# A change to a kernel

A Trainium2 kernel in raw Bass. Each change is traced through the code before it is run; then its result is given, and at the end why.

## The inputs

From the reference program:

~~~python
kernel_name = 'mk_adj_preln_d4_adj_r2_d5c449'
~~~

The reference program's inputs, by name, type and shape:

~~~text
x: float32 [8192, 64]
adj: float32 [8192, 8192]
L0_gnn_u: float32 [8192, 64]
L1_gnn_W: float32 [64, 128]
L2_gnn_t: float32 [1]
L3_gnn_W0: float32 [64, 64]
L3_gnn_b0: float32 [64]
L3_gnn_W1: float32 [64, 64]
L3_gnn_b1: float32 [64]
L3_gnn_W2: float32 [64, 64]
L3_gnn_b2: float32 [64]
~~~

## The kernel

This version passes the check below. Lines that stand in the diff are not repeated here, as marked.

~~~python
from contextlib import ExitStack
import concourse.bass as bass
from concourse import mybir
P = 128
N = 8192
D = 64
TILES = N // P
# ... lines 8 to 25 stand in the diff
    return BLOCKS * BLOCKS + (s - 2) * (BLOCKS * (BLOCKS + 1) // 2) + r * (r + 1) // 2
def squares_before(s, r):
# ... lines 28 to 34 stand in the diff
def place(eng, s, r):
    return r if s % 2 else in_register(eng, BLOCKS - 1 - r, BLOCKS - 1)
def row_blocks(eng, row):
    row(0, 0)
    with eng.Fori(0, BLOCKS // 2 - 1) as i:
# ... lines 40 to 265 stand in the diff
            def begin():
                dve.sem_clear(step)
                count[0] = 0
            def link(ins):
                count[0] += 1
                ins.then_inc(step, 1)
# ... lines 272 to 284 stand in the diff
                link(nc.vector.tensor_tensor(nt[:, :], nt[:, :], var[:, :], ALU.mult))
                link(nc.vector.tensor_scalar(nt[:, :], nt[:, :], -0.5, 1.5, ALU.mult, ALU.add))
                link(nc.vector.tensor_tensor(rstd[:, :], r0[:, :], nt[:, :], ALU.mult))
                if keep is None:
                    nc.vector.scalar_tensor_tensor(hb, xc[:, :, :], 0.0, wide(rstd), ALU.max,
                                                   ALU.mult).then_inc(h_ready, 1)
                    return
# ... lines 292 to 380 stand in the diff
    from concourse.bass_utils import run_bass_kernel_spmd
    def rows_on_partitions(a):
        return np.ascontiguousarray(np.asarray(a).reshape(TILES, P, D).transpose(1, 0, 2))
    weights = [(L3_gnn_W0, L3_gnn_b0), (L3_gnn_W1, L3_gnn_b1), (L3_gnn_W2, L3_gnn_b2)]
    arrays = {
        "x_in": rows_on_partitions(x),
# ... lines 387 to 393 stand in the diff
    }
    nc = bacc.Bacc("TRN2", target_bir_lowering=False, num_devices=1)
    aps = [nc.dram_tensor(name, a.shape, mybir.dt.from_np(a.dtype), kind="ExternalInput").ap()
           for name, a in arrays.items()]
    out = nc.dram_tensor("out", (P, TILES, D), F32, kind="ExternalOutput").ap()
    build(nc, *aps, out)
    r = run_bass_kernel_spmd(nc, [arrays], core_ids=[0])
    return np.ascontiguousarray(r.results[0]["out"].transpose(1, 0, 2)).reshape(N, D)
~~~

## The check

Each version is built for the chip and then run in the instruction-level simulator with its race detector on. The run must end, and the outputs must be finite and agree with the reference within bounds. A version can fail by a data race, a semaphore race, a deadlock, NaN or inf, wrong values, a read of memory that it has not written, or a refusal by the build. The simulator fills memory that was never written with NaN and refuses most reads of bytes that still belong to an earlier tile.

## Change 1, to the kernel above

~~~diff
--- before.py
+++ after.py
@@ -8,18 +8,23 @@
 BT = 8
 BLOCK = BT * P
 BLOCKS = N // BLOCK
+ST = 4
+CHUNK = 512
 PASSES = 6
-DEG_PASS, RELU_PASS, OUTER_PASS = 1, 2, 3
-SQUARED_FROM = 4
 LINEAR = {2: 0, 4: 1, 5: 2, 6: 3}
-HW = 2 * D + 2
+NORM = {1: 0, 2: 1, 3: 2}
+DIRECT = (3, 7)
+SPLIT = [k for k in range(BT) if k not in DIRECT]
 KEEP_FROM = 0.1
 KEEP_SCALE = 1.0 / 0.9
 EPS = 1e-5
+TURN_H_AT, PE_AT = 0, 2
+TAKE_AT, MIDDLE_AT, END_AT = 3, 4, 5
 ALU = mybir.AluOpType
 ACT = mybir.ActivationFunctionType
 AX = mybir.AxisListType.X
 F32 = mybir.dt.float32
+F32R = mybir.dt.float32r
 def bodies_before(s, r):
     if s == 1:
         return BLOCKS * r
@@ -28,7 +33,11 @@
     if s == 3:
         return r * (r - 1) // 2
     return BLOCKS * (BLOCKS - 1) // 2 + (s - 4) * (BLOCKS * (BLOCKS + 1) // 2) + r * (r + 1) // 2
-def in_register(eng, value, top):
+def square_splits_before(s, r):
+    return (s - 4) * (BLOCKS * (BLOCKS + 1) // 2) + r * (r + 1) // 2
+def static(r):
+    return isinstance(r, int)
+def in_register(eng, value, top=1 << 14):
     if static(value):
         return value
     return eng.snap(eng.to_reg(value), donate=True, min_val=0, max_val=top)
@@ -40,226 +49,344 @@
         row(eng.snap(2 * i + 1), 1)
         row(eng.snap(2 * i + 2), 0)
     row(BLOCKS - 1, 1)
-def static(r):
-    return isinstance(r, int)
+class Body:
+    def __init__(self, s, g, b, c, rb, jb, j, paired, corner):
+        self.s, self.rb, self.jb, self.j, self.paired, self.corner = s, rb, jb, j, paired, corner
+        self.loaded = g
+        self.squared = b
+        self.split = c
+def bodies(eng, s, r, run):
+    g = bodies_before(s, r)
+    b = squares_before(s, r) if s >= 3 else 0
+    c = square_splits_before(s, r) if s >= 4 else 0
+    g, b, c = [v if static(v) else eng.snap(v) for v in (g, b, c)]
+    rb = place(eng, s, r)
+    run(Body(s, g, b, c, rb, rb, r, False, True))
+    if s == 1 and not (static(r) and r == BLOCKS - 1):
+        with eng.Fori(r + 1, BLOCKS) as j:
+            run(Body(s, (BLOCKS - 1) * r + j, 0, 0, rb, j, j, False, False))
+    if not (static(r) and r == 0):
+        with eng.Fori(0, r) as j:
+            jb = place(eng, s, j)
+            run(Body(s, (BLOCKS - 1) * r + BLOCKS + j if s == 1 else g + 1 + j,
+                     b + j if s == 3 else b + 1 + j, c + 1 + j, rb, jb, j, s < PASSES, False))
+def half(s):
+    return slice(0, D) if s % 2 else slice(D, 2 * D)
 def build(nc, x_d, adj_d, u_d, w2_d, wl_d, eye_d, out_d):
     with ExitStack() as ctx:
-        def sb(name, shape):
-            return ctx.enter_context(nc.sbuf_tensor(name, shape, F32))
-        def ps(name, shape):
-            return ctx.enter_context(nc.psum_tensor(name, shape, F32))
+        def sb(name, shape, dt=F32):
+            return ctx.enter_context(nc.sbuf_tensor(name, shape, dt))
         def sem(name):
             return ctx.enter_context(nc.semaphore(name))
         adj = sb("adj", [P, BT, BLOCK])
-        sq = sb("sq", [P, BT, BLOCK])
-        h = sb("h", [P, TILES, HW])
+        hi = sb("hi", [P, BT, BLOCK], F32R)
+        lo = sb("lo", [P, BT, BLOCK], F32R)
+        h = sb("h", [P, TILES, 2 * D])
         x = sb("x", [P, TILES, D])
-        partial = sb("partial", [P, TILES, D])
-        rdeg = sb("rdeg", [P, TILES])
-        cat = sb("cat", [P, BT, 2 * D])
-        ycat = sb("ycat", [P, BT, 2 * D])
+        partial = sb("partial", [P, N])
+        stat_two = sb("stat_two", [P, ST, 2, P], F32R)
+        stat_one = sb("stat_one", [P, ST, 2, P], F32R)
+        stat_raw = sb("stat_raw", [P, ST, P])
+        tall = sb("tall", [P, BLOCK])
         lhs = sb("lhs", [P, BLOCK])
         w2 = sb("w2", [P, D])
         wl = sb("wl", [D + 1, 3, D])
         eye = sb("eye", [P, P])
+        ones = sb("ones", [P, P], F32R)
+        zeros = sb("zeros", [P, P], F32R)
         xc = sb("xc", [P, BT, D])
         xsq = sb("xsq", [P, BT, D])
-        rsum = sb("rsum", [P, BT])
-        mneg = sb("mneg", [P, BT])
-        vsum = sb("vsum", [P, BT])
-        var = sb("var", [P, BT])
-        std = sb("std", [P, BT])
-        r0 = sb("r0", [P, BT])
-        nt = sb("nt", [P, BT])
-        rstd = sb("rstd", [P, BT])
-        epsc = sb("epsc", [P, 1])
-        acc = ps("acc", [P, 4 * 512])
-        turned = ps("turned", [P, BLOCK])
-        lin = ps("lin", [P, BT * D])
+        degree_sum = lhs[0:D, :]
+        rsum, mneg, vsum, var, std, r0, nt, rstd = [
+            sb(name, [P, BT]) for name in ("rsum", "mneg", "vsum", "var", "std", "r0", "nt", "rstd")]
+        ps = ctx.enter_context(nc.psum_tensor("ps", [P, 8 * CHUNK], F32))
+        acc = [ps[:, 0:BLOCK], ps[:, BLOCK:2 * BLOCK]]
+        one_acc, two_acc = acc
+        degree = ps[:, 2 * BLOCK:3 * BLOCK]
+        lin = ps[:, 2 * BLOCK:2 * BLOCK + CHUNK]
+        turned = ps[:, 3 * BLOCK:4 * BLOCK]
         adj_loaded = [sem(f"adj_loaded{k}") for k in range(BT)]
         x_loaded = sem("x_loaded")
         u_loaded = sem("u_loaded")
         weights_loaded = sem("weights_loaded")
-        adj_used = sem("adj_used")
+        used = sem("used")
+        copied = sem("copied")
+        split = sem("split")
         squared = sem("squared")
-        sq_used = sem("sq_used")
-        consts_set = sem("consts_set")
-        acc_read = sem("acc_read")
-        h_ready = sem("h_ready")
-        y_ready = sem("y_ready")
-        y_turned = sem("y_turned")
+        square_hi = sem("square_hi")
+        square_split = sem("square_split")
+        staged = sem("staged")
+        stage_step = sem("stage_step")
+        acc_taken_act = sem("acc_taken_act")
+        acc_taken_dve = sem("acc_taken_dve")
+        tall_half = sem("tall_half")
+        tall_ready = sem("tall_ready")
+        h_copied = sem("h_copied")
+        h_turned = sem("h_turned")
+        tall_turned = sem("tall_turned")
         lhs_ready = sem("lhs_ready")
         lin_done = sem("lin_done")
+        h_ready = sem("h_ready")
         var_ready = sem("var_ready")
         std_ready = sem("std_ready")
         step = sem("step")
         out_ready = sem("out_ready")
         stored = sem("stored")
-        h_two = [h[:, :, c * D:(c + 1) * D] for c in range(2)]
-        def acc_tiles(s, parity):
-            if s == DEG_PASS:
-                return acc[:, :].rearrange("p (t c) -> p t c", t=BT)
-            return acc[:, parity * 1024:(parity + 1) * 1024].rearrange("p (t c) -> p t c", t=BT)
+        def row_done(s, r):
+            return BT * bodies_before(s, r + 1) + BT
+        def cols(rb):
+            return bass.ds(rb * BLOCK, BLOCK)
+        def before(s, r):
+            if static(r) and r == 0:
+                return (s - 1, BLOCKS - 1, 1)
+            return (s, r - 1, None)
         block = ctx.enter_context(nc.Block())
         @block.sync
         def _(sp):
-            def load(s, g, b, rb, jb):
+            def load(o):
                 for k in range(BT):
-                    tile = in_register(sp, rb * TILES + jb * BT + k, BLOCKS * TILES - 1)
-                    squares = in_register(sp, BT * b + k + 1, 1 << 14)
-                    if s <= 4:
-                        sp.wait_ge(adj_used, BT * g + k + 1 if s <= 3 else BT * bodies_before(4, 0) + k + 1)
-                    if s >= 3:
-                        sp.wait_ge(squared, squares)
+                    tile = in_register(sp, o.rb * TILES + o.jb * BT + k, BLOCKS * TILES - 1)
+                    free = BT * o.loaded + k + 1
+                    if o.s <= 2:
+                        sp.wait_ge(split, free)
+                    elif o.s == 3 or o.s == 4 and static(o.j) and o.j == 0 and o.corner or k in DIRECT:
+                        sp.wait_ge(used, free)
+                    else:
+                        sp.wait_ge(square_split, len(SPLIT) * o.split + SPLIT.index(k) + 1)
                     sp.dma_start(adj[:, k, :], adj_d[tile]).then_inc(adj_loaded[k], 16)
             for s in range(1, PASSES + 1):
-                def row(r, parity, s=s):
-                    g = bodies_before(s, r)
-                    b = squares_before(s, r) if s >= 3 else 0
-                    g = g if static(r) else sp.snap(g)
-                    b = b if static(b) else sp.snap(b)
-                    rb = place(sp, s, r)
-                    load(s, g, b, rb, rb)
-                    if s == 1 and not (static(r) and r == BLOCKS - 1):
-                        with sp.Fori(r + 1, BLOCKS) as j:
-                            load(s, (BLOCKS - 1) * r + j, 0, rb, j)
-                    if not (static(r) and r == 0):
-                        with sp.Fori(0, r) as j:
-                            load(s, (BLOCKS - 1) * r + BLOCKS + j if s == 1 else g + 1 + j, b + j if s == 3 else b + 1 + j,
-                                 rb, place(sp, s, j))
-                row_blocks(sp, row)
+                row_blocks(sp, lambda r, parity, s=s: bodies(sp, s, r, load))
+        @block.gpsimd
+        def _(pool):
+            def stage(o):
+                s, own = o.s, half(o.s)
+                pool.sem_clear(stage_step)
+                if s == 1 and not o.paired:
+                    if static(o.rb) and o.rb == 0:
+                        pool.wait_ge(h_ready, o.j + 1)
+                elif o.corner and static(o.j) and o.j == 0:
+                    pool.wait_ge(h_ready, BLOCKS * s)
+                elif o.paired:
+                    pool.wait_ge(h_ready, BLOCKS * s + o.j + 1)
+                steps = 0
+                for k in range(BT):
+                    pool.wait_ge(used, BT * o.loaded + BT - ST + k + 1)
+                    tile = h[:, bass.ds(o.jb * BT + k, 1), :].rearrange("p a c -> p (a c)")
+                    if s >= 4 and k in DIRECT:
+                        nc.gpsimd.tensor_copy(stat_raw[:, k % ST, :] if o.paired else stat_raw[:, k % ST, own],
+                                              tile if o.paired else tile[:, own]).then_inc(staged, 1)
+                        continue
+                    if s == 3:
+                        src, a, b = tile[:, own], stat_two[:, k % ST, 0, 0:D], stat_two[:, k % ST, 0, D:2 * D]
+                    elif o.paired:
+                        src, a, b = tile, stat_two[:, k % ST, 0, :], stat_two[:, k % ST, 1, :]
+                    else:
+                        src, a, b = tile[:, own], stat_one[:, k % ST, 0, own], stat_one[:, k % ST, 1, own]
+                    nc.gpsimd.tensor_copy(a, src).then_inc(stage_step, 1)
+                    steps += 1
+                    if s == 3 and o.paired:
+                        nc.gpsimd.tensor_copy(stat_raw[:, k % ST, :], tile).then_inc(stage_step, 1)
+                        steps += 1
+                    pool.wait_ge(stage_step, steps)
+                    nc.gpsimd.tensor_tensor(b, src, a.bitcast(F32), ALU.subtract).then_inc(staged, 1)
+            def fill(half_tiles, value):
+                nc.gpsimd.memset(half_tiles.bitcast(F32), value).then_inc(stage_step, 1)
+            for s in range(1, PASSES + 1):
+                if s in (1, 2, 5, 6):
+                    pool.sem_clear(stage_step)
+                    other = half(s + 1)
+                    if s > 1:
+                        pool.wait_ge(used, row_done(s - 1, BLOCKS - 1))
+                    fill(stat_one[:, :, 0, other], 1.0 if s == 1 else 0.0)
+                    fill(stat_one[:, :, 1, other], 0.0)
+                    pool.wait_ge(stage_step, 2)
+                row_blocks(pool, lambda r, parity, s=s: bodies(pool, s, r, stage))
+            for r in range(BLOCKS):
+                rb = place(pool, PASSES, r)
+                pool.wait_ge(out_ready, r + 1)
+                pool.dma_start(out_d[:, rb * BT:rb * BT + BT, :], x[:, rb * BT:rb * BT + BT, :]).then_inc(stored, 16)
+            pool.wait_ge(stored, 16 * BLOCKS)
         @block.tensor
         def _(pe):
-            def body(s, g, b, jb, parity, corner, single):
-                tiles = acc_tiles(s, parity)
-                own, nxt = s % 2, (s + 1) % 2
+            def products(out, st, k, moving, start=False):
+                for m in moving:
+                    for c in range(0, BLOCK, CHUNK):
+                        last = nc.tensor.matmul(out[:, c:c + CHUNK], st, m[:, k, c:c + CHUNK], start=start, stop=False,
+                                                skip_group_check=True)
+                    start = False
+                return last
+            def clear(out, whole):
+                for c in range(0, BLOCK, P if whole else CHUNK):
+                    nc.tensor.matmul(out[:, c:c + P], zeros[:, :], zeros[:, :], start=c % CHUNK == 0, stop=False,
+                                     skip_group_check=True)
+            def multiply(o, parity, steps):
+                s, own = o.s, half(o.s)
                 for k in range(BT):
-                    jt = jb * BT + k
-                    off = jt * HW
-                    hflat = h[:, :, :].rearrange("p t c -> p (t c)")
-                    raw = s <= 3
-                    start = corner is not None and k == 0
-                    if raw:
-                        pe.wait_ge(adj_loaded[k], 16 * g + 16)
-                        if single:
-                            lo, n = own * D, D
-                        elif s < 3:
-                            lo, n = 0, 2 * D
+                    pe.wait_ge(staged, BT * o.loaded + k + 1)
+                    start = o.corner and k == 0
+                    if s <= 3:
+                        pe.wait_ge(split, BT * o.loaded + BT + k + 1)
+                    elif k in DIRECT:
+                        pe.wait_ge(squared, BT * o.squared + k + 1)
+                    else:
+                        pe.wait_ge(square_split, len(SPLIT) * o.split + len(SPLIT) + SPLIT.index(k) + 1)
+                    if s == 3:
+                        last = products(one_acc, stat_two[:, k % ST, 0, :], k, (hi, lo), start)
+                        if o.paired:
+                            pe.wait_ge(squared, BT * o.squared + k + 1)
+                            last = products(two_acc, stat_raw[:, k % ST, :], k, (adj,))
+                    elif s >= 4 and k in DIRECT:
+                        if o.paired:
+                            last = products(acc[parity], stat_raw[:, k % ST, :], k, (adj,))
                         else:
-                            lo, n = own * D, D
-                        if s == DEG_PASS:
-                            n = n + 1
-                        for t in range(BT):
-                            last = nc.tensor.matmul(
-                                tiles[:, t, lo:lo + n], adj[:, k, t * P:(t + 1) * P], hflat[:, bass.ds(off + lo, n)],
-                                start=start and t % (2 if s == 1 else 4) == 0, stop=False, skip_group_check=True)
-                        last.then_inc(adj_used, 1)
-                    if s > 3 or (s == 3 and not single):
-                        pe.wait_ge(squared, BT * b + BT + k + 1)
-                        if s == 3:
-                            lo, n = nxt * D, D
-                        elif single:
-                            lo, n = own * D, D
-                        else:
-                            lo, n = 0, 2 * D
-                        for t in range(BT):
-                            last = nc.tensor.matmul(
-                                tiles[:, t, lo:lo + n], sq[:, k, t * P:(t + 1) * P], hflat[:, bass.ds(off + lo, n)],
-                                start=start and t % 4 == 0, stop=False, skip_group_check=True)
-                        last.then_inc(sq_used, 1)
-                    if corner and k == BT // 2 - 1:
-                        corner[0]()
-                    if corner and k == BT - 1:
-                        corner[1]()
-            def turn(s, n):
-                src = cat if s == RELU_PASS else ycat
-                pe.wait_ge(y_ready, n + 1)
+                            last = products(acc[parity][own, :], stat_raw[:, k % ST, own], k, (adj,))
+                    else:
+                        out = acc[parity] if s > 1 else two_acc if o.paired else one_acc
+                        st = stat_two if o.paired else stat_one
+                        products(out, st[:, k % ST, 0, :], k, (hi, lo), start)
+                        last = products(out, st[:, k % ST, 1, :], k, (hi,))
+                        if s == 1 and o.paired:
+                            last = products(degree, ones[:, :], k, (hi, lo))
+                    last.then_inc(used, 1)
+                    for do in steps.get(k, ()):
+                        do()
+            def turn_h(r):
+                pe.wait_ge(h_copied, r + 1)
+                if not (static(r) and r == 0):
+                    pe.wait_ge(tall_half, BLOCKS + r)
                 for t in range(BT):
-                    last = nc.tensor.transpose(turned[:, t * P:(t + 1) * P], src[:, t, :], eye[:, :])
-                last.then_inc(y_turned, 1)
-            def linear(s, n):
-                k = P if s == RELU_PASS else D + 1
-                w = w2[:, :] if s == RELU_PASS else wl[:, LINEAR[s] - 1, :]
-                pe.wait_ge(lhs_ready, n + 1)
+                    last = nc.tensor.transpose(turned[:, t * P:(t + 1) * P], lhs[:, t * P:(t + 1) * P], eye[:, :])
+                last.then_inc(h_turned, 1)
+            def turn_sums(s, r):
+                if s == 1:
+                    pe.wait_ge(tall_ready, r + 1)
+                else:
+                    pe.wait_ge(acc_taken_dve, 2 * BLOCKS + r + 1)
+                    pe.wait_ge(tall_half, 2 * BLOCKS + r + 1)
                 for t in range(BT):
-                    last = nc.tensor.matmul(lin[:, t * D:(t + 1) * D], lhs[0:k, t * P:(t + 1) * P], w[0:k, :],
-                                            start=True, stop=True)
+                    last = nc.tensor.transpose(turned[:, t * P:(t + 1) * P], tall[:, t * P:(t + 1) * P], eye[:, :])
+                last.then_inc(tall_turned, 1)
+            def linear(s, r):
+                w = w2[:, :] if s == 2 else wl[:, LINEAR[s] - 1, :]
+                src = tall[:, :] if s == 2 else lhs[0:D + 1, :]
+                if s > 2:
+                    pe.wait_ge(acc_taken_dve, BLOCKS * (s - 1) + r + 1)
+                else:
+                    pe.wait_ge(lhs_ready, r + 1)
+                    pe.wait_ge(tall_half, BLOCKS + r + 1)
+                for t in range(BT):
+                    last = nc.tensor.matmul(lin[:, t * D:(t + 1) * D], src[:, t * P:(t + 1) * P], w, start=True, stop=True)
                 last.then_inc(lin_done, 1)
-            pe.wait_ge(consts_set, 1)
+            def steps_behind(s, r):
+                if s in (1, 3):
+                    return {PE_AT: [lambda: turn_sums(s, r)]}
+                if s == 2:
+                    return {TURN_H_AT: [lambda: turn_h(r)], PE_AT: [lambda: linear(s, r)]}
+                return {PE_AT: [lambda: linear(s, r)]}
+            pe.wait_ge(used, BT)
+            pe.wait_ge(split, BT)
             pe.wait_ge(weights_loaded, 48)
-            nothing = (lambda: None, lambda: None)
             for s in range(1, PASSES + 1):
                 def row(r, parity, s=s):
                     first = static(r) and r == 0
-                    g = bodies_before(s, r)
-                    b = squares_before(s, r) if s >= 3 else 0
-                    g = g if static(r) else pe.snap(g)
-                    b = b if static(b) else pe.snap(b)
-                    rb = place(pe, s, r)
-                    done = BLOCKS * (s - 1) + r
-                    if first:
-                        pe.wait_ge(h_ready, BLOCKS * (s - 1) + (1 if s == 1 else BLOCKS))
-                    if s == 1 and not first or s == 2 and first:
-                        pe.wait_ge(acc_read, done)
-                    elif s == PASSES and not first:
-                        pe.wait_ge(y_ready, LINEAR[s] * BLOCKS + r - 1)
-                    elif s > 1:
-                        pe.wait_ge(acc_read, done - 1)
-                    steps = nothing
-                    if s in LINEAR and not first:
-                        n = LINEAR[s] * BLOCKS + r - 1
-                        steps = (lambda: turn(s, n), lambda: linear(s, n))
-                    body(s, g, b, rb, parity, steps, True)
-                    if s == 1 and not (static(r) and r == BLOCKS - 1):
-                        with pe.Fori(r + 1, BLOCKS) as j:
-                            if first:
-                                pe.wait_ge(h_ready, j + 1)
-                            body(s, (BLOCKS - 1) * r + j, 0, j, parity, None, True)
-                    if not first:
-                        with pe.Fori(0, r) as j:
-                            jb = place(pe, s, j)
-                            if s < PASSES:
-                                pe.wait_ge(h_ready, BLOCKS * s + j + 1)
-                            body(s, (BLOCKS - 1) * r + BLOCKS + j if s == 1 else g + 1 + j, b + j if s == 3 else b + 1 + j,
-                                 jb, parity, None, s == PASSES)
+                    rows = BLOCKS * (s - 1) + r
+                    if s > 1 or not first:
+                        ago = 0 if s in (1, 3) or first else 1
+                        pe.wait_ge(acc_taken_dve, rows - ago)
+                        if s not in (2, 3, PASSES) or first and s != 3:
+                            pe.wait_ge(acc_taken_act, rows - ago - (BLOCKS if s > 2 else 0))
+                        elif s == 3 and not first:
+                            pe.wait_ge(acc_taken_act, BLOCKS + r)
+                    if s in (1, 3):
+                        clear(two_acc, first)
+                    if s == 1:
+                        clear(degree, first)
+                    behind = {} if first else steps_behind(*before(s, r)[:2])
+                    bodies(pe, s, r, lambda o: multiply(o, parity, behind if o.corner else {}))
                 row_blocks(pe, row)
-                if s in LINEAR:
-                    turn(s, LINEAR[s] * BLOCKS + BLOCKS - 1)
-                    linear(s, LINEAR[s] * BLOCKS + BLOCKS - 1)
+                for do in [do for _, dos in sorted(steps_behind(s, BLOCKS - 1).items()) for do in dos]:
+                    do()
         @block.scalar
         def _(act):
             act.dma_start(x[:, :, :], x_d).then_inc(x_loaded, 16)
-            act.dma_start(partial[:, :, :], u_d).then_inc(u_loaded, 16)
+            act.dma_start(partial[:, 0:TILES * D].rearrange("p (t d) -> p t d", d=D), u_d).then_inc(u_loaded, 16)
             act.dma_start(w2[:, :], w2_d).then_inc(weights_loaded, 16)
             act.dma_start(wl[:, :, :], wl_d).then_inc(weights_loaded, 16)
             act.dma_start(eye[:, :], eye_d).then_inc(weights_loaded, 16)
             def root(n):
                 act.wait_ge(var_ready, n + 1)
                 nc.scalar.activation(std[:, :], var[:, :], ACT.Sqrt).then_inc(std_ready, 1)
-            def square(g, b):
+            def square(o, k):
+                nc.scalar.activation(adj[:, k, :], adj[:, k, :], ACT.Square).then_inc(squared, 1)
+            def square_behind(o, k):
+                act.wait_ge(split, BT * o.loaded + BT + k + 1)
+                square(o, k)
+            def prepare(o, steps):
+                s = o.s
+                if s == 1 and static(o.rb) and o.rb == 0:
+                    root(o.j)
                 for k in range(BT):
-                    act.wait_ge(adj_loaded[k], 16 * g + 16)
-                    act.wait_ge(sq_used, BT * b + k + 1)
-                    nc.scalar.activation(sq[:, k, :], adj[:, k, :], ACT.Square).then_inc(squared, 1)
-            with act.Fori(0, BLOCKS) as c:
-                root(c)
+                    act.wait_ge(adj_loaded[k], 16 * o.loaded + 16)
+                    if s <= 3:
+                        act.wait_ge(used, BT * o.loaded + k + 1)
+                        nc.scalar.activation(hi[:, k, :], adj[:, k, :], ACT.Copy).then_inc(copied, 1)
+                        if s == 3 and o.paired and k >= 1:
+                            square_behind(o, k - 1)
+                    else:
+                        square(o, k)
+                    for do in steps.get(k, ()):
+                        do()
+                if s == 3 and o.paired:
+                    square_behind(o, BT - 1)
+            def take(s, r, parity):
+                rb = place(act, s, r)
+                done = in_register(act, row_done(s, r))
+                to = partial[half(s + 1), cols(rb)]
+                n = (BLOCKS if s == 2 else 2 * BLOCKS) + r
+                if s == 2:
+                    act.wait_ge(h_turned, r + 1)
+                    if not (static(r) and r == 0):
+                        act.wait_ge(lin_done, r)
+                    else:
+                        act.wait_ge(tall_turned, BLOCKS)
+                    nc.scalar.activation(tall[D:2 * D, :], turned[D:2 * D, :], ACT.Copy).then_inc(tall_half, 1)
+                    return
+                act.wait_ge(used, done)
+                if s == 1:
+                    if not (static(r) and r == 0):
+                        act.wait_ge(tall_turned, r)
+                    nc.scalar.activation(tall[:, :], one_acc, ACT.Copy).then_inc(tall_half, 1)
+                    nc.scalar.activation(to, two_acc[half(2), :], ACT.Copy).then_inc(acc_taken_act, 1)
+                elif s == 3:
+                    if static(r) and r == 0:
+                        act.wait_ge(lin_done, BLOCKS)
+                    else:
+                        act.wait_ge(tall_turned, BLOCKS + r)
+                    nc.scalar.activation(tall[D:2 * D, :], one_acc[D:2 * D, :], ACT.Copy).then_inc(tall_half, 1)
+                    nc.scalar.activation(to, two_acc[half(4), :], ACT.Copy).then_inc(acc_taken_act, 1)
+                elif s < PASSES:
+                    nc.scalar.activation(to, acc[parity][half(s + 1), :], ACT.Copy).then_inc(acc_taken_act, 1)
+            def copy_h(r):
+                rb = place(act, 2, r)
+                act.wait_ge(h_ready, 2 * BLOCKS)
+                if not (static(r) and r == 0):
+                    act.wait_ge(h_turned, r)
+                nc.scalar.activation(lhs[:, :].rearrange("p (t c) -> p t c", t=BT), h[:, bass.ds(rb * BT, BT), :],
+                                     ACT.Copy).then_inc(h_copied, 1)
+            def steps_behind(s, r, parity):
+                steps = {TAKE_AT: [lambda: take(s, r, parity)]}
+                if s == 2:
+                    steps[TURN_H_AT] = [lambda: copy_h(r)]
+                if s in NORM:
+                    steps[END_AT] = [lambda: root(BLOCKS * (1 + NORM[s]) + r)]
+                return steps
             for s in range(1, PASSES + 1):
                 def row(r, parity, s=s):
-                    first = static(r) and r == 0
-                    if s < SQUARED_FROM and not first:
-                        root(BLOCKS * s + r - 1)
-                    if s >= 3:
-                        g, b = bodies_before(s, r), squares_before(s, r)
-                        if not static(r):
-                            g, b = act.snap(g), act.snap(b)
-                        if s > 3:
-                            square(g, b)
-                        if not first:
-                            with act.Fori(0, r) as j:
-                                square(g + 1 + j, b + j if s == 3 else b + 1 + j)
+                    behind = {}
+                    if s > 1 or not (static(r) and r == 0):
+                        behind = steps_behind(*before(s, r)[:2], 1 - parity)
+                    bodies(act, s, r, lambda o: prepare(o, behind if o.corner else {}))
                 row_blocks(act, row)
-                if s < SQUARED_FROM:
-                    root(BLOCKS * s + BLOCKS - 1)
         @block.vector
         def _(dve):
             count = [0]
@@ -272,13 +399,14 @@
                 dve.wait_ge(step, count[0])
             def wide(v):
                 return v[:, :].unsqueeze(2).broadcast_to([P, BT, D])
-            def norm(xb, n, hb, keep=None):
+            def norm_begin(xb):
                 link(nc.vector.tensor_reduce(rsum[:, :], xb, AX, ALU.add))
                 link(nc.vector.tensor_scalar(mneg[:, :], rsum[:, :], -1.0 / D, None, ALU.mult))
                 link(nc.vector.tensor_tensor(xc[:, :, :], xb, wide(mneg), ALU.add))
                 link(nc.vector.tensor_tensor(xsq[:, :, :], xc[:, :, :], xc[:, :, :], ALU.mult))
                 link(nc.vector.tensor_reduce(vsum[:, :], xsq[:, :, :], AX, ALU.add))
                 nc.vector.tensor_scalar(var[:, :], vsum[:, :], 1.0 / D, EPS, ALU.mult, ALU.add).then_inc(var_ready, 1)
+            def norm_end(n, hb, keep=None):
                 dve.wait_ge(std_ready, n + 1)
                 link(nc.vector.reciprocal(r0[:, :], std[:, :]))
                 link(nc.vector.tensor_tensor(nt[:, :], r0[:, :], r0[:, :], ALU.mult))
@@ -292,89 +420,118 @@
                 link(nc.vector.scalar_tensor_tensor(xsq[:, :, :], xc[:, :, :], 0.0, wide(rstd), ALU.max, ALU.mult))
                 link(nc.vector.tensor_scalar(xc[:, :, :], keep, KEEP_FROM, KEEP_SCALE, ALU.is_ge, ALU.mult))
                 nc.vector.tensor_tensor(hb, xsq[:, :, :], xc[:, :, :], ALU.mult).then_inc(h_ready, 1)
-            nc.vector.memset(h[:, :, 2 * D:HW], 1.0).then_inc(adj_used, BT)
-            nc.vector.memset(ycat[:, :, D + 1:2 * D], 0.0).then_inc(squared, BT)
-            nc.vector.memset(ycat[:, :, D:D + 1], 1.0).then_inc(sq_used, BT)
-            nc.vector.memset(cat[:, :, :], 0.0).then_inc(consts_set, 1)
+            nc.vector.memset(zeros[:, :].bitcast(F32), 0.0).then_inc(used, BT)
+            nc.vector.memset(ones[:, :].bitcast(F32), 1.0).then_inc(split, BT)
+            nc.vector.memset(rsum[:, :], 0.0).then_inc(square_split, len(SPLIT))
+            dve.wait_ge(square_split, len(SPLIT))
             dve.wait_ge(x_loaded, 16)
             dve.wait_ge(u_loaded, 16)
-            with dve.Fori(0, BLOCKS) as c:
-                begin()
-                norm(x[:, bass.ds(c * BT, BT), :], c, h_two[1][:, bass.ds(c * BT, BT), :],
-                     keep=partial[:, bass.ds(c * BT, BT), :])
-            def finish(s, r, parity):
-                first = static(r) and r == 0
-                rb = place(dve, s, r)
-                xb = x[:, bass.ds(rb * BT, BT), :]
-                pb = partial[:, bass.ds(rb * BT, BT), :]
-                own = h_two[s % 2][:, bass.ds(rb * BT, BT), :]
-                nxt = h_two[(s + 1) % 2][:, bass.ds(rb * BT, BT), :]
-                tiles = acc_tiles(s, parity)
-                own_acc = tiles[:, :, (s % 2) * D:(s % 2) * D + D]
-                nxt_acc = tiles[:, :, ((s + 1) % 2) * D:((s + 1) % 2) * D + D]
-                begin()
-                if s < 3 or s == 3 and first:
-                    dve.wait_ge(adj_used, BT * bodies_before(s, r + 1) + BT)
-                else:
-                    dve.wait_ge(sq_used, BT * squares_before(s, r + 1) + BT)
-                def keep_partial():
-                    if s == PASSES:
-                        return
-                    if first:
-                        nc.vector.memset(pb, 0.0).then_inc(acc_read, 1)
-                    else:
-                        nc.vector.tensor_scalar(pb, nxt_acc, 1.0, None, ALU.mult).then_inc(acc_read, 1)
-                n = BLOCKS * s + r
-                if s == DEG_PASS:
-                    rd = rdeg[:, bass.ds(rb * BT, BT)]
-                    link(nc.vector.tensor_tensor(xb, xb, own_acc, ALU.add))
-                    link(nc.vector.tensor_scalar(nt[:, :].unsqueeze(2), tiles[:, :, 2 * D:2 * D + 1], 1.0, None, ALU.max))
-                    keep_partial()
-                    link(nc.vector.reciprocal(rd, nt[:, :]))
-                    norm(xb, n, nxt)
-                elif s == OUTER_PASS:
-                    link(nc.vector.tensor_tensor(xc[:, :, :], own_acc, pb, ALU.add))
-                    keep_partial()
-                    link(nc.vector.tensor_tensor(xsq[:, :, :], xc[:, :, :], own, ALU.mult))
-                    link(nc.vector.tensor_reduce(rsum[:, :], xsq[:, :, :], AX, ALU.add))
-                    link(nc.vector.tensor_scalar(mneg[:, :], rsum[:, :], -0.01, 1.0, ALU.mult, ALU.add))
-                    link(nc.vector.scalar_tensor_tensor(xb, own, -0.1, xb, ALU.mult, ALU.add))
-                    link(nc.vector.tensor_tensor(xb, xb, wide(mneg), ALU.add))
-                    norm(xb, n, nxt)
-                else:
-                    ln = LINEAR[s] * BLOCKS + r
-                    if s == RELU_PASS:
-                        rd = rdeg[:, bass.ds(rb * BT, BT)]
-                        link(nc.vector.tensor_tensor(xc[:, :, :], own_acc, pb, ALU.add))
-                        nc.vector.tensor_copy(cat[:, :, 0:D], own)
-                        keep_partial()
-                        nc.vector.tensor_tensor(cat[:, :, D:2 * D], xc[:, :, :],
-                                                rd.unsqueeze(2).broadcast_to([P, BT, D]), ALU.mult).then_inc(y_ready, 1)
-                    else:
-                        nc.vector.tensor_tensor(ycat[:, :, 0:D], own_acc, pb, ALU.add).then_inc(y_ready, 1)
-                        if s < PASSES:
-                            dve.wait_ge(y_ready, ln + 1)
-                            keep_partial()
-                    dve.wait_ge(y_turned, ln + 1)
-                    nc.vector.tensor_copy(lhs[:, :], turned[:, :]).then_inc(lhs_ready, 1)
-                    dve.wait_ge(lin_done, ln + 1)
-                    lint = lin[:, :].rearrange("p (t c) -> p t c", t=BT)
-                    if s == RELU_PASS:
+            def prepare(o, steps):
+                s = o.s
+                if s == 1 and static(o.rb) and o.rb == 0:
+                    begin()
+                    norm_begin(x[:, bass.ds(o.j * BT, BT), :])
+                    norm_end(o.j, h[:, bass.ds(o.j * BT, BT), half(1)],
+                             keep=partial[:, bass.ds(o.j * BT * D, BT * D)].rearrange("p (t d) -> p t d", d=D))
+                for k in range(BT):
+                    if s <= 3:
+                        dve.wait_ge(copied, BT * o.loaded + k + 1)
+                        nc.vector.tensor_tensor(lo[:, k, :], adj[:, k, :], hi[:, k, :].bitcast(F32),
+                                                ALU.subtract).then_inc(split, 1)
+                    elif k in SPLIT:
+                        n = len(SPLIT) * o.split + SPLIT.index(k) + 1
+                        dve.wait_ge(squared, BT * o.squared + k + 1)
+                        dve.wait_ge(used, BT * o.loaded + k + 1)
+                        nc.vector.tensor_scalar(hi[:, k, :], adj[:, k, :], 1.0, None, ALU.mult).then_inc(square_hi, 1)
+                        dve.wait_ge(square_hi, n)
+                        nc.vector.tensor_tensor(lo[:, k, :], adj[:, k, :], hi[:, k, :].bitcast(F32),
+                                                ALU.subtract).then_inc(square_split, 1)
+                    for do in steps.get(k, ()):
+                        do()
+            def steps_behind(s, r, parity):
+                def names():
+                    rb = place(dve, s, r)
+                    tiles = bass.ds(rb * BT, BT)
+                    return rb, x[:, tiles, :], h[:, tiles, half(s)], h[:, tiles, half(s + 1)]
+                def take():
+                    rb = place(dve, s, r)
+                    own = partial[half(s), cols(rb)]
+                    begin()
+                    dve.wait_ge(used, row_done(s, r))
+                    if s == 1:
+                        dve.wait_ge(tall_half, r + 1)
+                        nc.vector.tensor_tensor(tall[0:D, :], tall[0:D, :], two_acc[0:D, :],
+                                                ALU.add).then_inc(tall_ready, 1)
+                        nc.vector.tensor_tensor(degree_sum, tall[D:2 * D, :], degree[D:2 * D, :],
+                                                ALU.add).then_inc(acc_taken_dve, 1)
+                    elif s == 2:
+                        if static(r) and r == 0:
+                            dve.wait_ge(tall_turned, BLOCKS)
+                        link(nc.vector.tensor_tensor(tall[0:D, :], acc[parity][half(2), :], own, ALU.add))
+                        nc.vector.tensor_tensor(tall[0:D, :], tall[0:D, :], partial[0:D, cols(rb)],
+                                                ALU.mult).then_inc(lhs_ready, 1)
+                        dve.wait_ge(lhs_ready, r + 1)
+                        nc.vector.tensor_scalar(partial[half(3), cols(rb)], acc[parity][half(3), :], 1.0, None,
+                                                ALU.mult).then_inc(acc_taken_dve, 1)
+                    elif s == 3:
+                        if static(r) and r == 0:
+                            dve.wait_ge(lin_done, BLOCKS)
+                        nc.vector.tensor_tensor(tall[0:D, :], one_acc[0:D, :], own, ALU.add).then_inc(acc_taken_dve, 1)
+                    else:
+                        if s == 4 and static(r) and r == 0:
+                            dve.wait_ge(h_turned, BLOCKS)
+                            link(nc.vector.memset(lhs[D:D + 1, :], 1.0))
+                        nc.vector.tensor_tensor(lhs[0:D, :], acc[parity][half(s), :], own,
+                                                ALU.add).then_inc(acc_taken_dve, 1)
+                def middle():
+                    rb, xb, own, nxt = names()
+                    sums = turned.rearrange("p (t c) -> p t c", t=BT)
+                    lint = lin.rearrange("p (t c) -> p t c", t=BT)
+                    if s == 1:
+                        dve.wait_ge(tall_turned, r + 1)
+                        link(nc.vector.tensor_tensor(xb, sums[:, :, 0:D], xb, ALU.add))
+                        norm_begin(xb)
+                    elif s == 2:
+                        dve.wait_ge(lin_done, r + 1)
                         link(nc.vector.scalar_tensor_tensor(xb, lint, 0.0, xb, ALU.max, ALU.add))
-                        norm(xb, n, nxt)
+                        norm_begin(xb)
+                    elif s == 3:
+                        dve.wait_ge(tall_turned, BLOCKS + r + 1)
+                        link(nc.vector.tensor_reduce(xc[:, :, :], turned.rearrange("p (t a c) -> p t c a", t=BT, a=2),
+                                                     AX, ALU.add))
+                        link(nc.vector.tensor_tensor(xsq[:, :, :], xc[:, :, :], own, ALU.mult))
+                        link(nc.vector.tensor_reduce(rsum[:, :], xsq[:, :, :], AX, ALU.add))
+                        link(nc.vector.tensor_scalar(mneg[:, :], rsum[:, :], -0.01, 1.0, ALU.mult, ALU.add))
+                        link(nc.vector.scalar_tensor_tensor(xb, own, -0.1, xb, ALU.mult, ALU.add))
+                        link(nc.vector.tensor_tensor(xb, xb, wide(mneg), ALU.add))
+                        norm_begin(xb)
                     elif s < PASSES:
+                        dve.wait_ge(lin_done, LINEAR[s] * BLOCKS + r + 1)
                         nc.vector.tensor_scalar(nxt, lint, 1.0, None, ALU.mult).then_inc(h_ready, 1)
                     else:
+                        dve.wait_ge(lin_done, LINEAR[s] * BLOCKS + r + 1)
                         nc.vector.tensor_tensor(xb, lint, xb, ALU.add).then_inc(out_ready, 1)
+                def end():
+                    rb, xb, own, nxt = names()
+                    norm_end(BLOCKS * (1 + NORM[s]) + r, nxt)
+                    if s == 1:
+                        dve.wait_ge(acc_taken_dve, r + 1)
+                        link(nc.vector.tensor_scalar(degree_sum, degree_sum, 1.0, None, ALU.max))
+                        link(nc.vector.reciprocal(partial[0:D, cols(rb)], degree_sum))
+                steps = {TAKE_AT: [take], MIDDLE_AT: [middle]}
+                if s in NORM:
+                    steps[END_AT] = [end]
+                return steps
             for s in range(1, PASSES + 1):
-                row_blocks(dve, lambda r, parity, s=s: finish(s, r, parity))
-        @block.gpsimd
-        def _(pool):
-            with pool.Fori(0, BLOCKS) as r:
-                rb = place(pool, PASSES, r)
-                pool.wait_ge(out_ready, r + 1)
-                pool.dma_start(out_d[:, bass.ds(rb * BT, BT), :], x[:, bass.ds(rb * BT, BT), :]).then_inc(stored, 16)
-            pool.wait_ge(stored, 16 * BLOCKS)
+                def row(r, parity, s=s):
+                    behind = {}
+                    if s > 1 or not (static(r) and r == 0):
+                        behind = steps_behind(*before(s, r)[:2], 1 - parity)
+                    bodies(dve, s, r, lambda o: prepare(o, behind if o.corner else {}))
+                row_blocks(dve, row)
+            for _, dos in sorted(steps_behind(PASSES, BLOCKS - 1, 1).items()):
+                for do in dos:
+                    do()
 def kernel(x, adj, L0_gnn_u, L1_gnn_W, L2_gnn_t, L3_gnn_W0, L3_gnn_b0, L3_gnn_W1, L3_gnn_b1, L3_gnn_W2, L3_gnn_b2):
     import numpy as np
     import concourse.bacc as bacc
@@ -387,7 +544,7 @@
         "adj_in": np.ascontiguousarray(np.asarray(adj).reshape(BLOCKS, BLOCK, TILES, P).transpose(0, 2, 3, 1)).reshape(
             BLOCKS * TILES, P, BLOCK),
         "u_in": rows_on_partitions(L0_gnn_u),
-        "w2_in": np.ascontiguousarray(np.asarray(L1_gnn_W).T),
+        "w2_in": np.ascontiguousarray(np.roll(np.asarray(L1_gnn_W).T, D, axis=0)),
         "wl_in": np.ascontiguousarray(np.stack([np.concatenate([np.asarray(w).T, np.asarray(b)[None, :]], axis=0)
                                                 for w, b in weights], axis=1)),
         "eye_in": np.eye(P, dtype=np.float32),
~~~

### Trace

1. The diff, hunk by hunk.
   - Constants and imports: `ST`, `CHUNK`, `NORM`, `DIRECT=(3,7)`, `SPLIT`, step positions `TURN_H_AT=0`, `PE_AT=2`, `TAKE_AT=3`, `MIDDLE_AT=4`, `END_AT=5`, and `F32R`.
   - Helpers: `square_splits_before`, `static`, `Body`, `bodies`, `half`.
   - Buffers: `sq`, `cat`, `ycat`, `rdeg`, `epsc` go; `hi`, `lo`, `stat_*`, `tall`, `ones`, `zeros` come. `degree_sum = lhs[0:D, :]` is an alias. One `ps` covers all 8 PSUM banks.
   - Semaphores: a new set, including `used`, `split`, `h_copied`, `h_turned`, `acc_taken_*`.
   - Streams: sync loads; pool stages stationaries and stores; PE multiplies transposed; ACT copies, squares and takes; DVE splits, takes and normalises.
   - Host: `w2_in` is rolled by D rows.

2. Space. Five 32768-byte tensors (`adj`, `hi`, `lo`, `h`, `partial`) make 163840. `x` adds 16384, `stat_two` and `stat_one` 8192, `stat_raw` 2048, `tall` and `lhs` 8192, `xc` and `xsq` 4096, the weights and constants 2560, and the eight small ones 256. The total is 205568 bytes, against about 208 KiB. PSUM is exactly 16 KiB. Both fit.

3. Does row 0 read accumulator columns that were never written? `clear(two_acc, first)` with `whole` true writes all eight 128-column groups. For later rows only the bank-opening matmul runs. Its start clears the bank's bits, and the paired bodies then overwrite the rest. `one_acc` starts from `start = o.corner and k == 0`. This closes.

4. Can ACT and DVE collide in a PSUM bank in pass 1? ACT reads `two_acc[half(2), :]`, partitions 64-127, while DVE reads `two_acc[0:D, :]`, partitions 0-63. The Trainium skill's PSUM page states that different quadrants of one bank may be accessed at the same time. The `one_acc` read ends with `tall_half`, which DVE awaits. No fault here.

5. Body counting. `used` starts at 8, so body g, tile k completes at 8g+8+k+1. Body 64 (pass 2, row 0) runs `used` from 520 to 528. `hi[0]` for body 65 is rewritten after `used >= 521`, which is PE's finish of body 64, k=0. Slot reuse is sound.

6. The alias `degree_sum` in pass 1. `take` writes `lhs[0:64]`, and `end` runs, after `norm_end`, `tensor_scalar(degree_sum, degree_sum, ...)` and `reciprocal(partial..., degree_sum)`. Rows 0 to 6 are followed only by the next DVE `take`, whose predecessors are awaited through `link`. Row 7's `end` runs at DVE body 64, k=5, because `before(2, 0)` gives (1, 7).

7. Who uses `lhs` next? `copy_h(0)` on ACT writes all of `lhs` at body 65, k=0 (pass 2, row 1). Its waits are `act.wait_ge(h_ready, 2 * BLOCKS)`, i.e. 16, and `h_turned >= 0`, which is trivial. Is 16 late enough? It is eight from pass 0 and eight from pass 1. The sixteenth is attached to the `scalar_tensor_tensor` inside `norm_end` for row 7. The two `degree_sum` instructions come after that increment on DVE.

8. Does another wait on ACT's path cover them?
   - At body 65, k=0, `adj_loaded[0] >= 16*66` depends on sync's `split >= 521`, which is DVE's split of body 64, k=0.
   - `used >= 521` is PE's body 64, k=0. PE entered after `acc_taken_dve >= 8`, i.e. DVE's `take` at k=3.
   - ACT's `root(15)` waits for `var_ready`, signalled by `norm_begin` at DVE k=4.
   - ACT's tiles k=6 and k=7 of body 64 wait for loads freed by body 63 and for `used` of body 63.

   None of these reaches past DVE's `h_ready` increment. DVE's later `split` increments at k=5 to 7 were issued ahead of that step or are not awaited by ACT here. The maximum, the reciprocal and ACT's write of `lhs[0:64]` are therefore unordered.

9. Could timing separate them? After `root`, ACT has three 1024-column copies and then `copy_h`. DVE has a chain of small steps, a 512-element step, then the two 1024-column operations. The lengths are comparable, and an order by duration is no order. ACT's write can land before the reciprocal reads `degree_sum`, replacing degrees with h values.

10. Rows called with a register. Does `static(r) and r == 0` ever hold in a step behind a row? Row 0's step is called from row 1, inside `Fori`, with `r - 1` of a snapped register, which is not an int. So the `static` branches in `take` are never emitted.
    - For pass 2, the omitted `tall_turned` wait is covered by `used >= 528`, because PE turns before body 64 and matmuls complete in order.
    - For pass 3, the omitted `lin_done` wait is covered the same way by `row_done(3, 0)`.
    - For pass 4, the omitted branch also holds `memset(lhs[D:D + 1, :], 1.0)`. Partition 64 of `lhs` then keeps what `copy_h(7)` left, an h row, and `linear` with `lhs[0:D + 1, :]` multiplies the bias row by it.

    That gives wrong finite values unless the biases are zero; the inputs are left out.

11. Remaining places. `w2` rolled by 64 matches `tall` holding the mean in 0-63 and own h in 64-127. `copy_h` reads h columns that pass 2's `end` rewrites only after `lin_done`, which follows `h_copied`. `stage_step` is awaited in full before each `sem_clear`. Only `DIRECT` tiles are multiplied in plain F32 in passes 4 to 6, and they wait for `squared`. These hold. Whether the builder takes `memset` through `bitcast(F32)` as an F32R producer, the Trainium skill does not say.

12. Weighing. The unordered use of `lhs` at the border of passes 1 and 2 exists in every schedule and is met long before outputs are compared. The missing ones row is certain in the code but shows only at the end, and only with non-zero biases. The forecast is a data race on `lhs` between DVE's `degree_sum` operations and ACT's `copy_h`.

Verdict before the run: it fails with a data race (chance of passing: 13 in 100).

### Result

The version failed with a data race.

~~~text
RaceCondition: Single-core race (core 0)
WRITE(lhs) without proper synchronization with prior op READ(lhs) which is DVE instruction #769, but this WRITE is only synchronized with DVE instructions through #767.
Prior Instruction I-16026 : DVE Reciprocal wait:S[step]>=12 out=[dt.float32@partial_set+7168:[[8192, 64], [1, 1024]]] in=[dt.float32@lhs_set:[[1024, 64], [1, 1024]]]  update:S[step]++1
Current Instruction I-13848 : ACT Activation out=[dt.float32@lhs_set:[[1024, 128], [1, 1024]]] in=[dt.float32@h_set:R[Activation_tmp_13846][[8192, 128], [1, 1024]], 0, 1, 0] func=ActivationFunctionType.Copy  update:S[h_copied]++1
~~~

## Trying a fix

Steps 6 to 8 found this fault: DVE instruction #769 is the `Reciprocal` reading `degree_sum`, behind the `h_ready` increment, and I-13848 is `copy_h` writing `lhs`, synchronised only through #767. The increment must follow both degree operations. Step 10's missing `memset` of `lhs[D:D + 1, :]` is mended too.

~~~diff
--- before.py
+++ after.py
@@ -477,9 +477,9 @@
                         if static(r) and r == 0:
                             dve.wait_ge(lin_done, BLOCKS)
-                        nc.vector.tensor_tensor(tall[0:D, :], one_acc[0:D, :], own, ALU.add).then_inc(acc_taken_dve, 1)
-                    else:
-                        if s == 4 and static(r) and r == 0:
+                        if static(r) and r == BLOCKS - 1:
                             dve.wait_ge(h_turned, BLOCKS)
                             link(nc.vector.memset(lhs[D:D + 1, :], 1.0))
+                        nc.vector.tensor_tensor(tall[0:D, :], one_acc[0:D, :], own, ALU.add).then_inc(acc_taken_dve, 1)
+                    else:
                         nc.vector.tensor_tensor(lhs[0:D, :], acc[parity][half(s), :], own,
                                                 ALU.add).then_inc(acc_taken_dve, 1)
@@ -514,9 +514,9 @@
                 def end():
                     rb, xb, own, nxt = names()
-                    norm_end(BLOCKS * (1 + NORM[s]) + r, nxt)
                     if s == 1:
                         dve.wait_ge(acc_taken_dve, r + 1)
                         link(nc.vector.tensor_scalar(degree_sum, degree_sum, 1.0, None, ALU.max))
                         link(nc.vector.reciprocal(partial[0:D, cols(rb)], degree_sum))
+                    norm_end(BLOCKS * (1 + NORM[s]) + r, nxt)
                 steps = {TAKE_AT: [take], MIDDLE_AT: [middle]}
                 if s in NORM:
~~~

Both degree operations are awaited through `step` before `norm_end` issues the `h_ready` increment, so `copy_h` at 16 is ordered after them. The `memset` now stands at pass 3's row 7, a plain integer, after the eighth `h_turned` and before `linear` of pass 4. No tensor or semaphore is added, and the counts restart at `begin`. The risk is a fault in passes 2 to 6, where the run had not yet arrived; the recounted waits there hold. Chance of passing: 80 in 100.

The patched version passed the check.

The patch cures the race: both degree operations are complete before the sixteenth `h_ready`. It was not run on a chip. Other waiters on pass 1's `h_ready`, such as Pool's staging, now wait for them too, so that overlap is given up. The moved `memset` follows from the code, but no run tested it alone. The forecast's "passes 2 to 6, where the run had not yet arrived" is false of pass 2: the failing `copy_h` belongs to it. Its "must follow" is too strict: the same `h_ready` may stay where it was if `copy_h` also waits for an increment at the Reciprocal or after it.

## Why change 1 failed

The deciding rule comes from the code and the Trainium skill's overview: engines are ordered only by semaphores, and a wait for a compute instruction's increment covers that engine's compute up to it, not what its engine issues afterwards. Before the change DVE kept the degrees' reciprocals in `rdeg` and alone wrote `lhs`, so ACT had no write to order.

A chip could be harmed too: h values may replace degrees before the Reciprocal reads them. Not run.

The trace in hindsight. The forecast before the first run was right, and steps 6 to 8 decided it; they hold. In step 10, `used >= 528` covers only DVE's omitted `tall_turned` wait: ACT's `take` in pass 2 returns before its `used` wait and rests on `h_turned >= 1`, which PE signals after that turn. Recounts agree: 205568 bytes, `used` 520 to 528, `split` 521, 16*66 for `adj_loaded`, `root(15)`.

Step 9's "lengths are comparable" is an estimate the verdict does not need, and it leaves out that ACT's third copy waits for `used >= 521`, which PE reaches only after Pool has waited for the same sixteenth `h_ready`. The body numbers rest on `bodies_before`, printed partly in the kernel and partly in the diff, and the message's block 7 confirms the row.

Step 10's second fault, the never emitted ones row of `lhs`, follows from the code but was not reached by the failing run. The patched version sets that row in pass 3's last `take`, whose row number is a plain integer. Its pass does not show what the check would have said without that hunk. The result also settles the F32R `memset` doubt in step 11: a version is built before the race detector runs, so the builder took it.

To carry over. When a change aliases one buffer for two uses, find the last compute reads and writes of the old use on each engine and check that the new write is ordered after them, directly or through a chain of waits, by increments on compute instructions or an explicit drain at or after those instructions, above all where one pass's final row finishes inside the next pass.
